# Source tidy of the hand-synchronised ViT-tower kernel: semaphore declarations, one PE transpose call and the constants table

A Trainium2 kernel in raw Bass, reviewed for correctness before it was run.

## The reference

~~~python
import numpy as np
import jax
import jax.numpy as jnp
def _softmax(x, axis=-1):
    return jax.nn.softmax(x, axis=axis)
def _gelu(x):
    return jax.nn.gelu(x, approximate=True)
def _silu(x):
    return jax.nn.silu(x)
def _sigmoid(x):
    return jax.nn.sigmoid(x)
def _layernorm(x, axis=-1, eps=1e-05):
    m = jnp.mean(x, axis=axis, keepdims=True)
    v = jnp.var(x, axis=axis, keepdims=True)
    return (x - m) / jnp.sqrt(v + eps)
def _scatter_add(tgt, idx, src, axis=0):
    return tgt.at[idx].add(src)
def _segment_sum(src, seg, n):
    return jax.ops.segment_sum(src, seg, n)
kernel_name = 'mk_vit_tower_d1_tok_img256_r4_21b163'
def setup_inputs(seed: int=0):
    np.random.seed(seed)
    _w = jnp.asarray
    def _rec_inputs():
        import jax
        import jax.numpy as jnp
        _rk = jax.random.key(seed)
        x = -0.000392918 + 0.999932 * jax.random.normal(jax.random.fold_in(_rk, 1), (8, 1, 128, 512), jnp.float32)
        return x
    x = _rec_inputs()
    def _L0_tok_setup():
        import jax, jax.numpy as jnp
        import numpy as np
        PATCH = 8
        EMBED = 64
        N_MELS = 128
        N_FRAMES = 512
        BATCH = 64
        NUM_PATCHES = N_MELS // PATCH * (N_FRAMES // PATCH)
        key = jax.random.key(seed)
        k1, k2, k3, k4 = jax.random.split(key, 4)
        x = jax.random.normal(k1, (BATCH, 1, N_MELS, N_FRAMES), dtype=jnp.float32)
        W = jax.random.normal(k2, (EMBED, PATCH * PATCH), dtype=jnp.float32) * (1.0 / np.sqrt(PATCH * PATCH))
        b = jax.random.normal(k3, (EMBED,), dtype=jnp.float32) * 0.01
        pos_embed = jax.random.normal(k4, (1, NUM_PATCHES, EMBED), dtype=jnp.float32) * 0.02
        return {'x': x, 'W': W, 'b': b, 'pos_embed': pos_embed}
    _L0_tok_all = _L0_tok_setup()
    _L0_tok_in = {k: v for k, v in _L0_tok_all.items() if k in ('W', 'b', 'pos_embed')}
    del _L0_tok_all
    def _L0_attn_setup():
        import jax, jax.numpy as jnp
        import numpy as np
        NUM_HEADS = 8
        def _to_heads(y, R, C, H, hd):
            y = y.reshape(R, C, H, hd).transpose(0, 2, 1, 3)
            y = jnp.transpose(y, (2, 1, 0, 3)).reshape(1, H, C, R * hd)
            return y
        def _reference_tuple_inner(x, Wq, bq, Wk, bk, Wv, bv):
            R, C, E = x.shape
            H = NUM_HEADS
            hd = E // H
            q = _to_heads(x @ Wq.T + bq, R, C, H, hd)
            k = _to_heads(x @ Wk.T + bk, R, C, H, hd)
            v = _to_heads(x @ Wv.T + bv, R, C, H, hd)
            d = q.shape[-1]
            q = jax.nn.softmax(q, axis=-1)
            k = jax.nn.softmax(k, axis=-2)
            q = q * jnp.asarray(float(d) ** 0.5, dtype=q.dtype)
            attn_weights = jnp.einsum('bhnd,bhmd->bhnm', q, k).sum(0)
            context = jnp.einsum('bhnd,bhne->bhde', k, v)
            out = jnp.einsum('bhnd,bhde->hbne', q, context)
            out = out.reshape(H, C, R, hd)
            out = jnp.transpose(out, (2, 1, 0, 3)).reshape(R, C, E)
            return (out, attn_weights)
        key = jax.random.key(seed)
        ks = jax.random.split(key, 7)
        R, C, E = (16, 512, 64)
        x = jax.random.normal(ks[0], (R, C, E), dtype=jnp.float32)
        s = 0.02
        Wq = jax.random.normal(ks[1], (E, E), dtype=jnp.float32) * s
        bq = jax.random.normal(ks[2], (E,), dtype=jnp.float32) * s
        Wk = jax.random.normal(ks[3], (E, E), dtype=jnp.float32) * s
        bk = jax.random.normal(ks[4], (E,), dtype=jnp.float32) * s
        Wv = jax.random.normal(ks[5], (E, E), dtype=jnp.float32) * s
        bv = jax.random.normal(ks[6], (E,), dtype=jnp.float32) * s
        return {'x': x, 'Wq': Wq, 'bq': bq, 'Wk': Wk, 'bk': bk, 'Wv': Wv, 'bv': bv}
    _L0_attn_all = _L0_attn_setup()
    _L0_attn_in = {k: v for k, v in _L0_attn_all.items() if k in ('Wq', 'bq', 'Wk', 'bk', 'Wv', 'bv')}
    del _L0_attn_all
    def _L0_ffn_setup():
        import jax, jax.numpy as jnp
        import numpy as np
        B, S, D, E, H, K = (4, 1024, 64, 8, 128, 2)
        key = jax.random.key(seed)
        ks = jax.random.split(key, 6)
        x = jax.random.normal(ks[0], (B, S, D), jnp.float32)
        Wg = jax.random.normal(ks[1], (D, E), jnp.float32) * 0.02
        bg = jnp.zeros((E,), jnp.float32)
        W1 = jax.random.normal(ks[2], (E, D, H), jnp.float32) * 0.02
        b1 = jnp.zeros((E, H), jnp.float32)
        W2 = jax.random.normal(ks[3], (E, H, D), jnp.float32) * 0.02
        b2 = jnp.zeros((E, D), jnp.float32)
        return {'x': x, 'Wg': Wg, 'bg': bg, 'W1': W1, 'b1': b1, 'W2': W2, 'b2': b2}
    _L0_ffn_all = _L0_ffn_setup()
    _L0_ffn_in = {k: v for k, v in _L0_ffn_all.items() if k in ('Wg', 'bg', 'W1', 'b1', 'W2', 'b2')}
    del _L0_ffn_all
    return {'x': x, 'L0_tok_W': _L0_tok_in['W'], 'L0_tok_b': _L0_tok_in['b'], 'L0_tok_pos_embed': _L0_tok_in['pos_embed'], 'L0_attn_Wq': _L0_attn_in['Wq'], 'L0_attn_bq': _L0_attn_in['bq'], 'L0_attn_Wk': _L0_attn_in['Wk'], 'L0_attn_bk': _L0_attn_in['bk'], 'L0_attn_Wv': _L0_attn_in['Wv'], 'L0_attn_bv': _L0_attn_in['bv'], 'L0_ffn_Wg': _L0_ffn_in['Wg'], 'L0_ffn_bg': _L0_ffn_in['bg'], 'L0_ffn_W1': _L0_ffn_in['W1'], 'L0_ffn_b1': _L0_ffn_in['b1'], 'L0_ffn_W2': _L0_ffn_in['W2'], 'L0_ffn_b2': _L0_ffn_in['b2']}
def reference(x, L0_tok_W, L0_tok_b, L0_tok_pos_embed, L0_attn_Wq, L0_attn_bq, L0_attn_Wk, L0_attn_bk, L0_attn_Wv, L0_attn_bv, L0_ffn_Wg, L0_ffn_bg, L0_ffn_W1, L0_ffn_b1, L0_ffn_W2, L0_ffn_b2):
    import jax
    import jax.numpy as jnp
    def _L0_tok_ref(x, W, b, pos_embed):
        import jax, jax.numpy as jnp
        import numpy as np
        PATCH = 8
        EMBED = 64
        N_MELS = 128
        N_FRAMES = 512
        BATCH = 64
        NUM_PATCHES = N_MELS // PATCH * (N_FRAMES // PATCH)
        B = x.shape[0]
        mp, fp = (N_MELS // PATCH, N_FRAMES // PATCH)
        xs = x[:, 0]
        patches = xs.reshape(B, mp, PATCH, fp, PATCH).transpose(0, 1, 3, 2, 4).reshape(B, mp * fp, PATCH * PATCH)
        emb = jnp.einsum('bnk,ek->bne', patches, W) + b
        return emb + pos_embed
    def _L0_attn_ref(x, Wq, bq, Wk, bk, Wv, bv):
        import jax, jax.numpy as jnp
        import numpy as np
        NUM_HEADS = 8
        def _to_heads(y, R, C, H, hd):
            y = y.reshape(R, C, H, hd).transpose(0, 2, 1, 3)
            y = jnp.transpose(y, (2, 1, 0, 3)).reshape(1, H, C, R * hd)
            return y
        def _reference_tuple_inner(x, Wq, bq, Wk, bk, Wv, bv):
            R, C, E = x.shape
            H = NUM_HEADS
            hd = E // H
            q = _to_heads(x @ Wq.T + bq, R, C, H, hd)
            k = _to_heads(x @ Wk.T + bk, R, C, H, hd)
            v = _to_heads(x @ Wv.T + bv, R, C, H, hd)
            d = q.shape[-1]
            q = jax.nn.softmax(q, axis=-1)
            k = jax.nn.softmax(k, axis=-2)
            q = q * jnp.asarray(float(d) ** 0.5, dtype=q.dtype)
            attn_weights = jnp.einsum('bhnd,bhmd->bhnm', q, k).sum(0)
            context = jnp.einsum('bhnd,bhne->bhde', k, v)
            out = jnp.einsum('bhnd,bhde->hbne', q, context)
            out = out.reshape(H, C, R, hd)
            out = jnp.transpose(out, (2, 1, 0, 3)).reshape(R, C, E)
            return (out, attn_weights)
        return _reference_tuple_inner(x, Wq, bq, Wk, bk, Wv, bv)[0]
    def _L0_ffn_ref(x, Wg, bg, W1, b1, W2, b2):
        import jax, jax.numpy as jnp
        import numpy as np
        B, S, D, E, H, K = (4, 1024, 64, 8, 128, 2)
        Bv, Sv, Dv = x.shape
        gate_scores = x @ Wg + bg
        _, idx = jax.lax.top_k(gate_scores, K)
        mask = jax.nn.one_hot(idx, E, dtype=x.dtype).sum(axis=-2)
        xf = x.reshape(-1, Dv)
        mf = mask.reshape(-1, E)
        h = jax.nn.gelu(jnp.einsum('td,edh->teh', xf, W1) + b1[None], approximate=False)
        y = jnp.einsum('teh,ehd->ted', h, W2) + b2[None]
        out = jnp.einsum('ted,te->td', y, mf)
        return out.reshape(Bv, Sv, Dv)
    h = _L0_tok_ref(x, L0_tok_W, L0_tok_b, L0_tok_pos_embed)
    h = h + _L0_attn_ref(_layernorm(h, axis=-1), L0_attn_Wq, L0_attn_bq, L0_attn_Wk, L0_attn_bk, L0_attn_Wv, L0_attn_bv)
    h = h + _L0_ffn_ref(_layernorm(h, axis=-1), L0_ffn_Wg, L0_ffn_bg, L0_ffn_W1, L0_ffn_b1, L0_ffn_W2, L0_ffn_b2)
    return h
_drawn_inputs = setup_inputs
def setup_inputs(seed=0):
    import zlib
    import numpy as np
    out = dict(_drawn_inputs(seed))
    spreads = {'L0_ffn_bg': (0.0, 0.1), 'L0_ffn_b1': (0.0, 0.539), 'L0_ffn_b2': (0.0, 0.1)}
    factors = {'L0_tok_b': 3.119,
     'L0_attn_Wq': 8.0,
     'L0_attn_bq': 53.809,
     'L0_attn_Wk': 8.0,
     'L0_attn_bk': 42.011}
    for name, (base, spread) in spreads.items():
        noise = np.random.default_rng([zlib.crc32(name.encode()), seed]).standard_normal(out[name].shape)
        drawn = base * np.exp(spread * noise) if base else spread * noise
        out[name] = jnp.asarray(drawn.astype(out[name].dtype))
    for name, factor in factors.items():
        out[name] = (out[name] * factor).astype(out[name].dtype)
    return out
~~~

## The kernel before

This version passed the check below.

Parts that the change does not touch are left out, as marked.

~~~python
from contextlib import ExitStack
import concourse.bass as bass
from concourse import mybir
F32 = mybir.dt.float32
F32R = mybir.dt.float32r
ALU = mybir.AluOpType
ACT = mybir.ActivationFunctionType
AX = mybir.AxisListType
P = 128
R = 8
C = 1024
E = 64
NH = 8
HD = E // NH
PATCH = 8
ROW = R * E
NX = 8
HID = 128
NG = 16
GT = 4
GW = GT * E
NM = 18
KM = E + NM
EPS = 1e-5
BIG = float(2 ** 100)
FAR = -3.0e38
# ... lines 27 to 34 left out
def kernel_body(nc, x, tok_w, tok_b, pos, wq, bq, wk, bk, wv, bv, wg, bg, w1, b1, w2, b2,
                          c_ident, c_rows, c_coef, c_prio, c_bias, out):
    h_dram = nc.dram_tensor("residual_by_patch", (C, ROW), F32, kind="Internal").ap()
    with ExitStack() as ctx:
        def sb(name, shape, dt=F32):
            return ctx.enter_context(nc.sbuf_tensor(name, shape, dt))
        def sem(name):
            return ctx.enter_context(nc.semaphore(name))
        ident = sb("ident", [P, P])
        w_rows = sb("w_rows", [E, 4, 2, E])
        w_bd = sb("w_bd", [P, 4, P])
# ... lines 46 to 55 left out
        gelu_first = sb("gelu_first", [P, 8])
        w1_raw = sb("w1_raw", [P, NX, HID])
        w1_hh = sb("w1_hh", [P, NX, HID], F32R)
        aug_raw = sb("aug_raw", [KM, NX * HID])
        aug_round = sb("aug_round", [KM, NX * HID], F32R)
        aug_part = sb("aug_part", [KM, NX * HID])
        w_aug = sb("w_aug", [KM, NX * HID], F32R)
        coef = sb("coef", [KM, 2])
        b2_raw = sb("b2_raw", [KM, 2 * E])
        b2_round = sb("b2_round", [KM, 2 * E], F32R)
        b2_aug = sb("b2_aug", [KM, 2 * E], F32R)
        w2_sb = sb("w2_sb", [HID, NX, E])
        wg_raw = sb("wg_raw", [P, NX])
        wg_hl = sb("wg_hl", [P, 2 * NX], F32R)
        bg_sb = sb("bg_sb", [P, NX])
        prio = sb("prio", [P, NX])
        x_sb = sb("x_sb", [P, 2, PATCH, 32, PATCH])
        x_pt = sb("x_pt", [P, 32, 2, PATCH, PATCH])
        pt = sb("pt", [P, 4, NH, P])
        posb = sb("posb", [P, NH, E])
        h_sb = sb("h_sb", [P, NH, ROW])
        xc = sb("xc", [P, NH, ROW])
        sq = x_sb[:].rearrange("p q k f w -> p (q k f w)").rearrange("p (g f) -> p g f", g=NH)
        s1 = sb("s1", [P, NH, R])
        mean = sb("mean", [P, NH, R])
        s2 = sb("s2", [P, NH, R])
        var = sb("var", [P, NH, R])
        rstd = sb("rstd", [P, NH, R])
        xn = xc
        xnt = x_pt[:].rearrange("p f q k w -> p (f q k w)").rearrange("p (g b c) -> p g b c", g=NH, b=4)
        kmax_h = sb("kmax_h", [P, 2, E])
        kmax = sb("kmax", [E, 2])
        kdiag = sb("kdiag", [E, E])
        kmax_all = sb("kmax_all", [P, E])
        kb = sb("kb", [P, 2, R, NH, HD])
        qb = sb("qb", [P, 2, R, NH, HD])
        eq = sb("eq", [P, 2, NH, E])
        ek = sb("ek", [P, 2, NH, E])
        vb = sb("vb", [P, 2, NH, E + 1])
        qmax = sb("qmax", [P, 2, NH])
        qsum = sb("qsum", [P, 2, NH])
        qinv = sb("qinv", [P, 2, NH])
        kinv = sb("kinv", [P, 2])
        ctx_bd = sb("ctx_bd", [P, 2, P])
        eqt = sb("eqt", [P, 2, 4, P])
        att = sb("att", [P, NH * R, E])
        h2 = sb("h2", [P, NH, R, E])
        xc2 = sb("xc2", [P, 2, GT, E])
        sq2 = sb("sq2", [P, 2, GT, E])
        s1b = sb("s1b", [P, 2, GT])
        s2b = sb("s2b", [P, 2, GT])
        var2 = sb("var2", [P, 2, GT])
        rstd2 = sb("rstd2", [P, 2, GT])
        xn2 = sb("xn2", [P, 2, GT, E])
        xhl = [sb(f"xhl{n}", [P, 512], F32R) for n in range(2)]
        xm = [sb(f"xm{n}", [KM, 512], F32R) for n in range(2)]
        score = sb("score", [P, GT, NX])
        score2 = sb("score2", [P, GT, NX])
        hit = sb("hit", [P, GT, NX])
        pick = sb("pick", [P, 2, GT, NX])
        best = sb("best", [P, 4, GT])
        mask = sb("mask", [P, 2, GT, 32])
        hid = sb("hid", [HID, 2, 2, 512])
        aug_minus = hid[0:KM].rearrange("k a b c -> k (a b c)")[:, 0:NX * HID]
        ys = sb("ys", [P, 2, 512])
        osum = sb("osum", [P, GT, E])
        o_sb = xc[:].rearrange("p g (t f) -> p (g t) f", t=2)
        ps = ctx.enter_context(nc.psum_tensor("ps", [P, 8, 512], F32))
        ld_ident, ld_w, ld_bias = sem("ld_ident"), sem("ld_w"), sem("ld_bias")
        ld_x = [[sem(f"ld_x{part}_{n}") for n in range(4)] for part in range(2)]
        x_ready = [sem("x_ready_left"), sem("x_ready_right")]
        ld_ffn, ld_qkb, ld_bv = sem("ld_ffn"), sem("ld_qkb"), sem("ld_bv")
        res_out, res_in = sem("res_out"), sem("res_in")
        stored = [sem("stored_even"), sem("stored_odd")]
        zeroed, wt_ps, wbd_ready, posb_ready = sem("zeroed"), sem("wt_ps"), sem("wbd_ready"), sem("posb_ready")
        pt_ps, pt_act, pt_dve = sem("pt_ps"), sem("pt_act"), sem("pt_dve")
        rounded, ffn_w_ready, biasr_ready = sem("rounded"), sem("ffn_w_ready"), sem("biasr_ready")
        bias_rounded = sem("bias_rounded")
        emb_ps, h_ready, xc_ready, sq_ready = sem("emb_ps"), sem("h_ready"), sem("xc_ready"), sem("sq_ready")
        s1_ready, s2_ready, kmax_ready, qsum_ready = sem("s1_ready"), sem("s2_ready"), sem("kmax_ready"), sem("qsum_ready")
        mean_ready, var_ready, rstd_ready = sem("mean_ready"), sem("var_ready"), sem("rstd_ready")
        xn_ready, xnt_ps, xnt_ready = sem("xn_ready"), sem("xnt_ps"), sem("xnt_ready")
        q_ps, qmax_ready, qsub_done, eq_ready = sem("q_ps"), sem("qmax_ready"), sem("qsub_done"), sem("eq_ready")
        eqt_ps, eqt_ready, qinv_ready = sem("eqt_ps"), sem("eqt_ready"), sem("qinv_ready")
        k_ps, kmaxh_ready, kmaxt_ps, kdiag_ready = sem("k_ps"), sem("kmaxh_ready"), sem("kmaxt_ps"), sem("kdiag_ready")
        kmaxb_ps, kmaxb_ready, ksub_done, ek_ready = sem("kmaxb_ps"), sem("kmaxb_ready"), sem("ksub_done"), sem("ek_ready")
        vbias_ready = sem("vbias_ready")
        v_ps, vb_ready, ctx_ps, kinv_ready, ctx_ready = sem("v_ps"), sem("vb_ready"), sem("ctx_ps"), sem("kinv_ready"), sem("ctx_ready")
        att_ps, att_ready = sem("att_ps"), sem("att_ready")
        xc2_ready, sq2_ready, var2_ready, rstd2_ready = sem("xc2_ready"), sem("sq2_ready"), sem("var2_ready"), sem("rstd2_ready")
        xn2_ready, xt_ps, xh_ready, xmx_ready = sem("xn2_ready"), sem("xt_ps"), sem("xh_ready"), sem("xmx_ready")
        xhl_ready, gate_ps, score_read, mask_ready = sem("xhl_ready"), sem("gate_ps"), sem("score_read"), sem("mask_ready")
        mask_ps, xmm_ready = sem("mask_ps"), sem("xmm_ready")
        up_ps, hid_ready, down_ps = sem("up_ps"), sem("hid_ready"), sem("down_ps")
        ys_ready, yt_ps, out_ready = sem("ys_ready"), sem("yt_ps"), sem("out_ready")
        dve_chain = sem("dve_chain")
        block = ctx.enter_context(nc.Block())
        STEPS = range(-2, NH - 1)
        LAST = NH - 1
        def at_block(stage, g):
            if 0 <= g < NH:
                stage(g)
        B_EMB, B_K, B_Q, B_V, B_KMAX, B_CTX, B_EQT, B_ATT = range(8)
        B_DOWN, B_T, B_GATE, B_YT = 4, 5, 6, 7
        def tiles(t, odd):
            return t.rearrange("k (t o c) -> k o t c", o=2, c=P)[:, odd]
        def tiles_ps(odd):
            return ps[odd * E:(odd + 1) * E, B_T, 0:2 * P].rearrange("k (t c) -> k t c", t=2)
        def load_x(eng, fh):
            images = x.rearrange("(q b) o (m p) c -> q (b o m) p c", q=2, p=PATCH)
            for part in range(2):
                for q in range(2):
                    at = fh * 256 + part * 128
                    eng.dma_start(x_sb[fh * 64:(fh + 1) * 64, q, :, part * 16:(part + 1) * 16, :]
                                  .rearrange("m p f w -> m p (f w)"),
                                  images[q, :, :, at:at + 128]).then_inc(ld_x[part][2 * fh + q], 16)
        def regroup_x(eng, copy, part, fh, q):
            at, f = slice(fh * 64, (fh + 1) * 64), slice(part * 16, (part + 1) * 16)
            eng.wait_ge(ld_x[part][2 * fh + q], 16)
            copy(x_pt[at, f, q].rearrange("m f p w -> m p f w"), x_sb[at, q, :, f]).then_inc(x_ready[part], 1)
        def patches_out(t):
            return (pt[:].rearrange("k b g (m a f) -> k f a (b g m)", m=2, a=2)[:, 4 * t:4 * t + 4],
                    ps[:, t, :].rearrange("k (f a c) -> k f a c", f=4, a=2))
        @block.sync
        def _(sp):
            sp.dma_start(ident[:], c_ident).then_inc(ld_ident, 16)
            load_x(sp, 0)
            sp.dma_start(tokb_sb[:], tok_b.partition_broadcast(P)).then_inc(ld_bias, 16)
            sp.dma_start(posb[:], pos[0].rearrange("(g c) e -> c g e", g=NH)).then_inc(ld_bias, 16)
            sp.wait_ge(zeroed, 2)
            for n, b in enumerate((bq, bk)):
                for row in range(2):
                    sp.dma_start(bias_raw[row:row + 1, n, :], b.rearrange("(a e) -> a e", a=1)).then_inc(ld_qkb, 16)
            sp.dma_start(bias_coef[:], c_bias).then_inc(ld_qkb, 16)
            sp.dma_start(bv_sb[:].rearrange("c h d -> c (h d)"), bv.partition_broadcast(P)).then_inc(ld_bv, 16)
            w1_in = w1.rearrange("x d h -> d x h")
            for half in range(2):
                sp.dma_start(w1_raw[half * E:(half + 1) * E], w1_in).then_inc(ld_ffn, 16)
            sp.dma_start(aug_raw[0:E].rearrange("d (x h) -> d x h", x=NX), w1_in).then_inc(ld_ffn, 16)
            sp.dma_start(aug_raw[E:E + 16], c_rows).then_inc(ld_ffn, 16)
            for n in range(2):
                sp.dma_start(aug_raw[E + 16 + n:E + 17 + n],
                             b1.rearrange("(a x) h -> a (x h)", a=1)).then_inc(ld_ffn, 16)
            for n in range(2):
                sp.dma_start(b2_raw[E + 8:E + 16, n * E:(n + 1) * E], b2).then_inc(ld_ffn, 16)
            sp.dma_start(coef[:], c_coef).then_inc(ld_ffn, 16)
            sp.dma_start(w2_sb[:], w2.rearrange("x h d -> h x d")).then_inc(ld_ffn, 16)
            for half in range(2):
                sp.dma_start(wg_raw[half * E:(half + 1) * E], wg).then_inc(ld_ffn, 16)
            sp.dma_start(bg_sb[:], bg.partition_broadcast(P)).then_inc(ld_ffn, 16)
            sp.dma_start(prio[:], c_prio).then_inc(ld_ffn, 16)
            res_rows = h_dram.rearrange("(g c) f -> g c f", g=NH)
            with sp.Fori(0, NH) as g:
                sp.wait_ge(h_ready, g + 1)
                sp.dma_start(res_rows[g], h_sb[:, g, :]).then_inc(res_out, 16)
            sp.wait_ge(res_out, 16 * NH)
            sp.dma_start(h2[:].rearrange("a j r e -> a (j r e)"),
                         h_dram.rearrange("(a j) f -> a (j f)", j=8)).then_inc(res_in, 16)
            out_v = out.rearrange("r (a j) e -> j a r e", j=8)
            with sp.Fori(0, NG // 2) as j:
                for half in range(2):
                    sp.wait_ge(out_ready, 2 * j + half + 1)
# ... lines 218 to 222 left out
        def _(pool):
# ... lines 224 to 248 left out
            def values_bias(g):
                pool.wait_ge(vb_ready, g + 1)
                if g == 0:
                    pool.wait_ge(ld_bv, 16)
# ... lines 253 to 270 left out
            def norm2(u, p, first=False):
                pool.wait_ge(var2_ready, u + 1)
                nc.gpsimd.tensor_tensor(rstd2[:, p], var2[:, p], minus_half[:, 0:GT], ALU.pow)\
                    .then_inc(rstd2_ready, 1)
                pool.wait_ge(rstd2_ready, u + 1)
                if not first:
                    pool.wait_ge(xt_ps, u - 1)
# ... lines 278 to 301 left out
        def _(act):
# ... lines 303 to 324 left out
            def values(g):
                act.wait_ge(v_ps, g + 1)
                nc.scalar.activation(vb[:, g % 2, :, 0:E].rearrange("c h (r d) -> c r h d", r=R),
                                     ps[:, B_V, :].rearrange("c (r h d) -> c r h d", r=R, h=NH), ACT.Copy)\
                    .then_inc(vb_ready, 1)
            def exp_keys(g):
                act.wait_ge(ksub_done, g + 1)
                nc.scalar.activation(ek[:, g % 2].rearrange("c h (r d) -> c r h d", r=R), kb[:, g % 2], ACT.Exp)\
                    .then_inc(ek_ready, 1)
            def context_scaled(g):
                act.wait_ge(kinv_ready, g + 1)
                for half in (slice(0, E), slice(E, P)):
                    nc.scalar.activation(ctx_bd[half, g % 2, half], ps[half, B_CTX, 0:E], ACT.Copy,
                                         scale=kinv[half, g % 2:g % 2 + 1]).then_inc(ctx_ready, 1)
            def queries_copy(g):
                act.wait_ge(eqt_ps, g + 1)
                nc.scalar.activation(eqt[:, g % 2].rearrange("k b c -> k (b c)"), ps[:, B_EQT, :], ACT.Copy)\
                    .then_inc(eqt_ready, 1)
            for s in STEPS:
# ... lines 344 to 355 left out
                if s == 4:
                    nc.scalar.activation(aug_part[:], aug_raw[:], ACT.Copy, scale=coef[:, 0:1]).then_inc(rounded, 1)
                    nc.scalar.activation(b2_round[:], b2_raw[:], ACT.Copy).then_inc(rounded, 1)
                    nc.scalar.activation(wg_hl[:, 0:NX], wg_raw[:], ACT.Copy).then_inc(rounded, 1)
                    act.wait_ge(rounded, 2)
                    nc.scalar.activation(aug_minus, aug_round[:].bitcast(F32), ACT.Copy, scale=coef[:, 1:2])\
                        .then_inc(rounded, 1)
            keys_max_copy(LAST)
# ... lines 364 to 369 left out
            def squares(u, p):
                act.wait_ge(xc2_ready, u + 1)
                nc.scalar.activation(sq2[:, p], xc2[:, p], ACT.Square).then_inc(sq2_ready, 1)
            def tokens_high(u, p):
                act.wait_ge(xt_ps, u + 1)
# ... lines 375 to 415 left out
        def _(dve):
# ... lines 417 to 426 left out
            for t in range(0, 8, 2):
                dve.wait_ge(pt_ps, t + 1)
                dst, src = patches_out(t)
                nc.vector.tensor_copy(dst, src).then_inc(pt_dve, 1)
            def rows(t, g):
                return t[:, g, :].rearrange("c (r e) -> c r e", r=R)
            def embed(g):
                dve.wait_ge(emb_ps, g + 1)
                nc.vector.tensor_tensor(rows(h_sb, g), rows(ps, B_EMB),
                                        posb[:, g, :].unsqueeze(1).to_broadcast([P, R, E]), ALU.add)\
                    .then_inc(h_ready, 1)
            def sum1(g):
                dve.wait_ge(h_ready, g + 1)
                nc.vector.tensor_reduce(s1[:, g, :], rows(h_sb, g), AX.X, ALU.add).then_inc(s1_ready, 1)
            def mean1(g):
                dve.wait_ge(s1_ready, g + 1)
                if g < 2:
                    nc.vector.scalar_tensor_tensor(out=rows(xc, g), in0=s1[:, g, :].unsqueeze(2).to_broadcast([P, R, E]),
                                                   scalar=-1.0 / E, in1=rows(h_sb, g), op0=ALU.mult, op1=ALU.add)\
                        .then_inc(xc_ready, 1)
                else:
                    nc.vector.tensor_scalar(mean[:, g, :], s1[:, g, :], 1.0 / E, None, ALU.mult)\
                        .then_inc(mean_ready, 1)
            def squares_sum(g):
                dve.wait_ge(sq_ready, g + 1)
                nc.vector.tensor_reduce(s2[:, g, :], rows(sq, g), AX.X, ALU.add).then_inc(s2_ready, 1)
            def variance(g):
                dve.wait_ge(s2_ready, g + 1)
                nc.vector.tensor_scalar(var[:, g, :], s2[:, g, :], 1.0 / E, EPS, ALU.mult, ALU.add)\
                    .then_inc(var_ready, 1)
            def bank(b):
                return ps[:, b, :].rearrange("c (r h d) -> c r h d", r=R, h=NH)
            def queries_max(g):
                dve.wait_ge(q_ps, g + 1)
# ... lines 461 to 476 left out
            def keys_diagonal(g):
                dve.wait_ge(kmax_ready, g + 1)
                nc.vector.tensor_scalar(kdiag[:], ident[0:E, 0:E], kmax[:, g % 2:g % 2 + 1], None, ALU.mult)\
                    .then_inc(kdiag_ready, 1)
            def keys_minus_max(g):
# ... lines 482 to 485 left out
            def keys_inverse(g):
                dve.wait_ge(ctx_ps, g + 1)
                nc.vector.reciprocal(kinv[:, g % 2:g % 2 + 1], ps[:, B_CTX, E:E + 1]).then_inc(kinv_ready, 1)
            def queries_sum(g):
                dve.wait_ge(eq_ready, g + 1)
# ... lines 491 to 550 left out
            def slab(u):
                return h2[:].rearrange("a j r e -> a (j r) e")[:, bass.ds(u * GT, GT), :]
            def centre(u, p):
                chain.link(nc.vector.tensor_tensor(slab(u), slab(u), att[:, bass.ds(u * GT, GT), :], ALU.add))
                dve.nop(nofuse=True)
                chain.link(nc.vector.tensor_reduce(s1b[:, p], slab(u), AX.X, ALU.add))
                nc.vector.scalar_tensor_tensor(out=xc2[:, p], in0=s1b[:, p].unsqueeze(2).to_broadcast([P, GT, E]),
                                               scalar=-1.0 / E, in1=slab(u), op0=ALU.mult, op1=ALU.add)\
                    .then_inc(xc2_ready, 1)
            def variance2(u, p):
                dve.wait_ge(sq2_ready, u + 1)
                chain.link(nc.vector.tensor_reduce(s2b[:, p], sq2[:, p], AX.X, ALU.add))
                nc.vector.tensor_scalar(var2[:, p], s2b[:, p], 1.0 / E, EPS, ALU.mult, ALU.add)\
                    .then_inc(var2_ready, 1)
            def split_tokens(u, p):
                for odd in range(2):
                    dve.wait_ge(xh_ready, 2 * u + odd + 1)
                    nc.vector.tensor_tensor(tiles(xhl[p][E:P], odd), tiles_ps(odd),
                                            tiles(xhl[p][0:E], odd).bitcast(F32), ALU.subtract).then_inc(xhl_ready, 1)
            def spread(t):
                return t.unsqueeze(2).to_broadcast([P, GT, NX])
            def top_one(scores, b, n):
                chain.link(nc.vector.tensor_reduce(best[:, 2 * n], scores[:], AX.X, ALU.max))
                chain.link(nc.vector.tensor_tensor(hit[:], scores[:], spread(best[:, 2 * n]), ALU.is_equal))
                chain.link(nc.vector.tensor_tensor(hit[:], hit[:], prio[:].unsqueeze(1).to_broadcast([P, GT, NX]),
                                                   ALU.mult))
                chain.link(nc.vector.tensor_reduce(best[:, 2 * n + 1], hit[:], AX.X, ALU.max))
                chain.link(nc.vector.tensor_tensor(pick[:, n], hit[:], spread(best[:, 2 * n + 1]), ALU.is_equal))
            def route(u, p):
                dve.wait_ge(gate_ps, u + 1)
                gates = ps[:, B_GATE, 0:GT * 2 * NX].rearrange("c (t w x) -> c t w x", t=GT, w=2)
                chain.link(nc.vector.tensor_tensor(score[:], gates[:, :, 0], bg_sb[:].unsqueeze(1)
# ... lines 583 to 589 left out
                nc.vector.tensor_scalar(mask[:, p, :, 0:NX], mask[:, p, :, NX:2 * NX], -1.0, 1.0, ALU.mult, ALU.add)\
                    .then_inc(mask_ready, 1)
            def experts_copy(u, p):
                dve.wait_ge(down_ps, 4 * u + 4)
                nc.vector.tensor_copy(ys[:, p], ps[:, B_DOWN, :]).then_inc(ys_ready, 1)
            def result(u, p):
                dve.wait_ge(yt_ps, u + 1)
                yt = ps[:, B_YT, :].rearrange("c (t y) -> c t y", t=GT)
                chain.link(nc.vector.tensor_tensor(osum[:], yt[:, :, 0:E], slab(u), ALU.add))
                nc.vector.tensor_tensor(o_sb[:, u, :].rearrange("a (r e) -> a r e", r=GT), yt[:, :, E:2 * E],
                                        osum[:], ALU.add).then_inc(out_ready, 1)
            def group(u, p, done=True, prep=True, norm=True, split=True):
                if prep and split:
                    dve.wait_ge(up_ps, 4 * u)
                    split_tokens(u + 1, 1 - p)
                if done:
                    experts_copy(u - 1, 1 - p)
                if prep:
                    route(u + 1, 1 - p)
                if norm:
                    centre(u + 3, 1 - p)
                if done:
                    result(u - 1, 1 - p)
                if norm:
                    variance2(u + 3, 1 - p)
            dve.wait_ge(res_in, 16)
            dve.wait_ge(att_ready, NH)
            centre(0, 0)
            variance2(0, 0)
            attended_rest()
            centre(1, 1)
            variance2(1, 1)
            split_tokens(0, 0)
            route(0, 0)
            split_tokens(1, 1)
            dve.wait_ge(att_ready, NH + 1)
            centre(2, 0)
            variance2(2, 0)
            group(0, 0, done=False, split=False)
            base, before = chain.value, chain.links
            with dve.Fori(0, 6) as i:
                chain.value = base + i * (2 * 18)
                group(2 * i + 1, 1)
                group(2 * i + 2, 0)
                assert chain.links - before == 2 * 18
            chain.value = base + 12 * 18
            group(13, 1, norm=False)
            group(14, 0, norm=False)
            group(15, 1, prep=False, norm=False)
            experts_copy(15, 1)
            result(15, 1)
        @block.tensor
        def _(pe):
            def keep_clock(n, bank):
                for _ in range(n):
                    nc.tensor.transpose(ps[:, bank, 384:512], ident[:], ident[:])
            pe.wait_ge(ld_ident, 16)
            keep_clock(20, 7)
            pe.wait_ge(ld_w, 16 * 4)
            for n in range(4):
                mm = nc.tensor.transpose(ps[:, 7, n * E:(n + 1) * E],
                                         w_rows[:, n].rearrange("o a e -> o (a e)"), ident[0:E, 0:E])
            mm.then_inc(wt_ps, 1)
            for t in range(8):
                if t == 0:
                    keep_clock(8, 0)
                if t % 4 == 0:
                    pe.wait_ge(x_ready[t // 4], 4)
                if t == 7:
                    pe.wait_ge(wbd_ready, 2)
                for f in range(4):
                    mm = nc.tensor.transpose(ps[:, t, f * P:(f + 1) * P], x_pt[:, 4 * t + f].rearrange("m q p w -> m (q p w)"), ident[:])
                mm.then_inc(pt_ps, 1)
            pe.wait_ge(pt_act, 4)
            pe.wait_ge(pt_dve, 4)
            def embed(g):
                if g:
                    pe.wait_ge(h_ready, g)
                    if g >= 2:
                        pe.wait_ge(xnt_ready, g - 1)
                for b in range(4):
                    mm = nc.tensor.matmul(ps[:, B_EMB, :].rearrange("c (q b e) -> c b q e", q=2, b=4)[:, b],
                                          pt[:, b, g, :], w_bd[:, 0, :], start=True, stop=True)
                mm.then_inc(emb_ps, 1)
            def transpose_tokens(g):
                pe.wait_ge(xn_ready, g + 1)
                pe.wait_ge(h_ready, min(g + 2, NH))
                if g:
                    pe.wait_ge(xnt_ready, g)
                for b in range(4):
                    mm = nc.tensor.transpose(ps[:, B_EMB, b * P:(b + 1) * P], xn[:, g, b * P:(b + 1) * P], ident[:])
                mm.then_inc(xnt_ps, 1)
            def project(g, bank, n, done, bias=True):
                if bias:
                    nc.tensor.matmul(ps[:, bank, :], bias_sel[:],
                                     bias_rows[:, n - 1, :].unsqueeze(1).to_broadcast([P, R, E]),
                                     start=True, stop=False, skip_group_check=True)
                for b in range(4):
                    mm = nc.tensor.matmul(ps[:, bank, b * P:(b + 1) * P], xnt[:, g, b, :], w_bd[:, n, :],
                                          start=not bias, stop=(not bias or b == 3), skip_group_check=True)
                mm.then_inc(done, 1)
            def project_queries(g):
                pe.wait_ge(xnt_ready, g + 1)
                if g:
                    pe.wait_ge(qsub_done, g)
                project(g, B_Q, 1, q_ps)
            def project_keys(g):
                pe.wait_ge(xnt_ready, g + 1)
                if g:
                    pe.wait_ge(ksub_done, g)
                project(g, B_K, 2, k_ps)
            def project_values(g):
                if g:
                    pe.wait_ge(vb_ready, g)
                project(g, B_V, 3, v_ps, bias=False)
            def keys_max(g):
                pe.wait_ge(kmaxh_ready, g + 1)
                if g:
                    pe.wait_ge(kmaxb_ready, g)
                nc.tensor.transpose(ps[0:E, B_KMAX, 0:P], kmax_h[:, g % 2], ident[:]).then_inc(kmaxt_ps, 1)
            def keys_max_spread(g):
                pe.wait_ge(kdiag_ready, g + 1)
                nc.tensor.matmul(ps[:, B_KMAX, P:P + E], ones_row[:], kdiag[:], start=True, stop=True)\
                    .then_inc(kmaxb_ps, 1)
            def transpose_queries(g):
                pe.wait_ge(eq_ready, g + 1)
                if g:
                    pe.wait_ge(eqt_ready, g)
                for n in range(4):
                    mm = nc.tensor.transpose(ps[:, B_EQT, n * P:(n + 1) * P],
                                             eq[:, g % 2, 2 * n:2 * n + 2, :].rearrange("c h f -> c (h f)"), ident[:])
                mm.then_inc(eqt_ps, 1)
            def context(g):
                pe.wait_ge(ek_ready, g + 1)
                pe.wait_ge(vbias_ready, g + 1)
                if g:
                    pe.wait_ge(ctx_ready, 2 * g)
                for h in range(NH):
                    for half in range(2):
                        mm = nc.tensor.matmul(ps[half * E:(half + 1) * E, B_CTX, 0:E + 1], ek[:, g % 2, h, :],
                                              vb[:, g % 2, h, :], start=(h == 0), stop=(h == NH - 1))
                mm.then_inc(ctx_ps, 1)
            def attend(g):
                pe.wait_ge(eqt_ready, g + 1)
                pe.wait_ge(ctx_ready, 2 * (g + 1))
                if g == LAST:
                    pe.wait_ge(qsub_done, NH)
                elif g:
                    pe.wait_ge(att_ready, g)
                for n in range(4):
                    bank = B_ATT if g < LAST else B_EMB if n else B_Q
                    mm = nc.tensor.matmul(ps[:, bank, n * P:(n + 1) * P], eqt[:, g % 2, n, :], ctx_bd[:, g % 2, :],
                                          start=True, stop=True)
                    if n == 3 or (n == 0 and g == LAST):
                        mm.then_inc(att_ps, 1)
            for s in STEPS:
                if s == 0:
# ... lines 747 to 770 left out
            def transpose2(u, p):
                pe.wait_ge(xn2_ready, u + 1)
                pe.nop(nofuse=True)
                for t in range(2):
                    mm = nc.tensor.transpose(ps[:, B_T, t * P:(t + 1) * P],
                                             xn2[:, p, 2 * t:2 * t + 2, :].rearrange("a t e -> a (t e)"), ident[:])
                mm.then_inc(xt_ps, 1)
            def gate(u, p):
                pe.wait_ge(xhl_ready, 2 * u + 2)
                for t in range(GT):
                    mm = nc.tensor.matmul(ps[:, B_GATE, t * 2 * NX:(t + 1) * 2 * NX], xhl[p][:, t * P:(t + 1) * P],
                                          wg_hl[:], start=True, stop=True)
                mm.then_inc(gate_ps, 1)
            def transpose_mask(u, p):
                pe.wait_ge(mask_ready, u + 1)
                nc.tensor.transpose(ps[:, B_GATE, 0:P], mask[:, p].rearrange("a t m -> a (t m)"), ident[:])\
                    .then_inc(mask_ps, 1)
            def up(u, p, pair, wait_bank=True):
                if wait_bank:
                    pe.wait_ge(hid_ready, 4 * u + pair - 1)
                for k in range(2):
                    e = 2 * pair + k
                    bank = 2 * (pair % 2) + k
                    nc.tensor.matmul(ps[:, bank, :], w1_hh[:, e, :], xhl[p][:], start=True, stop=False)
                    mm = nc.tensor.matmul(ps[:, bank, :], w_aug[:, e * HID:(e + 1) * HID], xm[p][:],
                                          start=False, stop=True)
                mm.then_inc(up_ps, 1)
            def down(u, pair):
                pe.wait_ge(hid_ready, 4 * u + pair + 1)
                for k in range(2):
                    mm = nc.tensor.matmul(ps[k * E:(k + 1) * E, B_DOWN, :], w2_sb[:, 2 * pair + k, :],
                                          hid[:, pair % 2, k, :], start=False, stop=(pair == 3),
                                          skip_group_check=True)
                mm.then_inc(down_ps, 1)
            def down_bias(u, p):
                nc.tensor.matmul(ps[:, B_DOWN, :], b2_aug[:], xm[p][:], start=True, stop=False,
                                 skip_group_check=True)
            def transpose_result(u, p):
                pe.wait_ge(ys_ready, u + 1)
                for t in range(GT):
                    mm = nc.tensor.transpose(ps[:, B_YT, t * P:(t + 1) * P], ys[:, p, t * P:(t + 1) * P], ident[:])
                mm.then_inc(yt_ps, 1)
            def group(u, p, first=False, prep=True):
                if prep and not first:
                    pe.wait_ge(xhl_ready, 2 * u + 2)
                    transpose2(u + 1, 1 - p)
                pe.wait_ge(xmx_ready, u + 1)
                pe.wait_ge(xmm_ready, u + 1)
                up(u, p, 0, not first)
                if not first:
                    down(u - 1, 3)
                if prep:
                    gate(u + 1, 1 - p)
                up(u, p, 1, not first)
                if not first:
                    pe.wait_ge(ys_ready, u)
                down_bias(u, p)
                down(u, 0)
                up(u, p, 2)
                down(u, 1)
                if not first:
                    transpose_result(u - 1, 1 - p)
                if prep:
                    transpose_mask(u + 1, 1 - p)
                up(u, p, 3)
                down(u, 2)
            keep_clock(35, B_CTX)
            pe.wait_ge(att_ready, NH + 1)
            pe.wait_ge(ffn_w_ready, 4)
            transpose2(0, 0)
            keep_clock(5, B_YT)
            gate(0, 0)
            transpose2(1, 1)
            keep_clock(26, B_YT)
            transpose_mask(0, 0)
            group(0, 0, first=True)
            with pe.Fori(0, 6) as i:
                group(2 * i + 1, 1)
                group(2 * i + 2, 0)
            group(13, 1)
            group(14, 0)
            group(15, 1, prep=False)
            down(15, 3)
            transpose_result(15, 1)
_INS = ['x', 'L0_tok_W', 'L0_tok_b', 'L0_tok_pos_embed', 'L0_attn_Wq', 'L0_attn_bq', 'L0_attn_Wk', 'L0_attn_bk',
        'L0_attn_Wv', 'L0_attn_bv', 'L0_ffn_Wg', 'L0_ffn_bg', 'L0_ffn_W1', 'L0_ffn_b1', 'L0_ffn_W2', 'L0_ffn_b2']
def _constants(np):
    rows = np.zeros((16, NX, HID), np.float32)
    for e in range(NX):
        rows[e, e, :] = -BIG
    coef = np.zeros((KM, 2), np.float32)
    coef[0:E] = (1.0, -1.0)
    coef[E:E + 16] = (1.0, 0.0)
    coef[E + 16] = (0.0, 1.0)
    coef[E + 17] = (1.0, -1.0)
    prio = np.tile(np.arange(NX, 0, -1, dtype=np.float32), (P, 1))
    bias = np.zeros((P, 2), np.float32)
    bias[0] = (0.0, 1.0)
    bias[1] = (1.0, -1.0)
    return {"ident": np.eye(P, dtype=np.float32), "rows": rows.reshape(16, NX * HID), "coef": coef, "prio": prio, "bias": bias}
def kernel(**inputs):
    import numpy as _np
    import concourse.bacc as _bacc
    from concourse import mybir as _mybir
    from concourse.bass_utils import run_bass_kernel_spmd as _run
    nc = _bacc.Bacc("TRN2", target_bir_lowering=False, num_devices=1)
    arrays, args = {}, []
    for name in _INS:
        a = _np.ascontiguousarray(inputs[name])
        arrays[f"in_{name}_dram"] = a
        args.append(nc.dram_tensor(f"in_{name}_dram", a.shape, _mybir.dt.from_np(a.dtype), kind="ExternalInput").ap())
    for name, a in _constants(_np).items():
        arrays[f"const_{name}_dram"] = a
        args.append(nc.dram_tensor(f"const_{name}_dram", a.shape, _mybir.dt.from_np(a.dtype), kind="ExternalInput").ap())
    args.append(nc.dram_tensor("out_0_dram", (R, C, E), _mybir.dt.float32, kind="ExternalOutput").ap())
    kernel_body(nc, *args)
    r = _run(nc, [arrays], core_ids=[0])
    return r.results[0]["out_0_dram"]
~~~

## The change

The edit cleans up the source without altering the program it emits. Long semaphore declaration lines are split, the semaphore `score_read` is dropped from the router group as unused, and two other long lines are wrapped: the patch transpose on the tensor engine and the dictionary returned by `_constants`. Every engine's instruction stream, wait value and buffer stays as it was in the version that passed.

~~~diff
--- before.py
+++ after.py
@@ -139,13 +139,15 @@
         eqt_ps, eqt_ready, qinv_ready = sem("eqt_ps"), sem("eqt_ready"), sem("qinv_ready")
         k_ps, kmaxh_ready, kmaxt_ps, kdiag_ready = sem("k_ps"), sem("kmaxh_ready"), sem("kmaxt_ps"), sem("kdiag_ready")
         kmaxb_ps, kmaxb_ready, ksub_done, ek_ready = sem("kmaxb_ps"), sem("kmaxb_ready"), sem("ksub_done"), sem("ek_ready")
         vbias_ready = sem("vbias_ready")
-        v_ps, vb_ready, ctx_ps, kinv_ready, ctx_ready = sem("v_ps"), sem("vb_ready"), sem("ctx_ps"), sem("kinv_ready"), sem("ctx_ready")
+        v_ps, vb_ready, ctx_ps = sem("v_ps"), sem("vb_ready"), sem("ctx_ps")
+        kinv_ready, ctx_ready = sem("kinv_ready"), sem("ctx_ready")
         att_ps, att_ready = sem("att_ps"), sem("att_ready")
-        xc2_ready, sq2_ready, var2_ready, rstd2_ready = sem("xc2_ready"), sem("sq2_ready"), sem("var2_ready"), sem("rstd2_ready")
+        xc2_ready, sq2_ready = sem("xc2_ready"), sem("sq2_ready")
+        var2_ready, rstd2_ready = sem("var2_ready"), sem("rstd2_ready")
         xn2_ready, xt_ps, xh_ready, xmx_ready = sem("xn2_ready"), sem("xt_ps"), sem("xh_ready"), sem("xmx_ready")
-        xhl_ready, gate_ps, score_read, mask_ready = sem("xhl_ready"), sem("gate_ps"), sem("score_read"), sem("mask_ready")
+        xhl_ready, gate_ps, mask_ready = sem("xhl_ready"), sem("gate_ps"), sem("mask_ready")
         mask_ps, xmm_ready = sem("mask_ps"), sem("xmm_ready")
         up_ps, hid_ready, down_ps = sem("up_ps"), sem("hid_ready"), sem("down_ps")
         ys_ready, yt_ps, out_ready = sem("ys_ready"), sem("yt_ps"), sem("out_ready")
         dve_chain = sem("dve_chain")
@@ -657,9 +659,10 @@
                     pe.wait_ge(x_ready[t // 4], 4)
                 if t == 7:
                     pe.wait_ge(wbd_ready, 2)
                 for f in range(4):
-                    mm = nc.tensor.transpose(ps[:, t, f * P:(f + 1) * P], x_pt[:, 4 * t + f].rearrange("m q p w -> m (q p w)"), ident[:])
+                    mm = nc.tensor.transpose(ps[:, t, f * P:(f + 1) * P],
+                                             x_pt[:, 4 * t + f].rearrange("m q p w -> m (q p w)"), ident[:])
                 mm.then_inc(pt_ps, 1)
             pe.wait_ge(pt_act, 4)
             pe.wait_ge(pt_dve, 4)
             def embed(g):
@@ -866,9 +869,10 @@
     prio = np.tile(np.arange(NX, 0, -1, dtype=np.float32), (P, 1))
     bias = np.zeros((P, 2), np.float32)
     bias[0] = (0.0, 1.0)
     bias[1] = (1.0, -1.0)
-    return {"ident": np.eye(P, dtype=np.float32), "rows": rows.reshape(16, NX * HID), "coef": coef, "prio": prio, "bias": bias}
+    return {"ident": np.eye(P, dtype=np.float32), "rows": rows.reshape(16, NX * HID), "coef": coef,
+            "prio": prio, "bias": bias}
 def kernel(**inputs):
     import numpy as _np
     import concourse.bacc as _bacc
     from concourse import mybir as _mybir
~~~

## The check

The check is the build for the chip, then a run in the instruction-level simulator with its race detector on. The run must end, and the outputs must be finite and agree with the reference within bounds. The ways it can end:

A. it passes
B. a data race: two accesses to the same memory (SBUF, PSUM or DRAM) that nothing orders, a PSUM bank conflict among them
C. a semaphore race: a wait that different increments can meet, or an increment or clear that is not ordered with a wait and can change what the wait sees
D. deadlock or hang: instructions wait on each other for ever, whether the build finds the cycle, the simulator stops, or the run times out
E. NaN or inf turns up in an output or on the way
F. wrong values: finite, but they differ from the reference by more than the check allows
G. a read of memory that was never written or still holds another tile's data, or an access out of bounds
H. the build refuses the kernel: no space, an operand or instruction that the hardware rules do not allow, or a check of the builder such as low-precision accumulation
I. the chip stops the program with an error

## The review, before the run

The earlier version passed the same check, so the question is whether any hunk changes what is emitted.

**Semaphore declarations.** `v_ps, vb_ready, ctx_ps` and `kinv_ready, ctx_ready` hold the same five names, in the same order and with the same strings, as the old single line. `xc2_ready, sq2_ready` and `var2_ready, rstd2_ready` likewise hold the same four. No name is bound to another name's string. The only difference is that `score_read` is gone. By my count the listing declares 89 semaphores before and 88 after, below the 256 on the core that the Trainium skill's overview gives, of which some are reserved. Later semaphores may take another hardware index, but all uses go through the Python names.

**Is `score_read` used?** This place deserves the least trust. A remaining use would raise a NameError while the kernel is built. No visible line uses the name, but parts of `route`, the Pool stream and the ACT stream are not shown. The best evidence is the link count in the DVE loop, which asserts `chain.links - before == 2 * 18`.
- Outside `route`, one group has 2 links in `centre`, 1 in `variance2` and 1 in `result`, so `route` must hold 14.
- The first score add and two `top_one` calls of 5 give 11.
- The hidden lines 583 to 589 therefore hold 3 more links. A second gate half, the masking of the first pick and the sum of the picks would fill them.

Those reads of the gate bank are thus ordered by `dve_chain`, and nothing there needs a separate signal.

**Would B_GATE need that signal?** `gate(u)` writes columns 0:64 of bank 6, and DVE reads them after `dve.wait_ge(gate_ps, u + 1)`. The next writer is `transpose_mask(u)`, behind `pe.wait_ge(mask_ready, u + 1)`. `mask_ready` is incremented by the last op of `route`, after the linked score reads, so it already covers that write-after-read. The following `gate(u + 1)` comes in `group(u)` after `pe.wait_ge(xmm_ready, u + 1)`, which by its name and place marks the evacuation of the transposed mask. A `score_read` wait would add nothing, which fits a leftover declaration. Had some wait on it mattered and been removed, that removal would appear in the diff; no `wait_ge` or `then_inc` line is touched.

**PE transpose.** The wrapped call keeps the output `ps[:, t, f * P:(f + 1) * P]`, the input `x_pt[:, 4 * t + f]` with the same rearrange, and `ident[:]`. It remains inside `for f in range(4)`, and `mm.then_inc(pt_ps, 1)` remains outside it. `pt_ps` still climbs once per t, to 8, and DVE's wait of `t + 1` on even t still matches.

**Constants.** The dictionary keeps the keys in the order ident, rows, coef, prio, bias. `kernel` appends the arguments by iterating over it, and that order matches `c_ident, c_rows, c_coef, c_prio, c_bias`. Values and shapes are unchanged.

**Other checks.**
- Loop counts: `chain.value = base + i * (2 * 18)` and `base + 12 * 18` are untouched, so dynamic waits keep their values.
- Aliases such as `sq` on `x_sb`, `xnt` on `x_pt`, `o_sb` on `xc` and `aug_minus` on `hid` are unchanged, and so is their ordering.
- PSUM: no bank number, start flag or stop flag changes. The bias-first groups in `project` and `down_bias` are as they were.
- Space and dtypes: no tensor is added or resized.
- Numerics: the arithmetic is identical, so the result should match the earlier one.
- Syntax: the continuation lines sit inside open parentheses or braces, and the indentation of the enclosing blocks is kept.

The one way to fail is a hidden use of the dropped name, and the earlier structure argues against it.

Chances: A 0.95, B 0.01, C 0.005, D 0.005, E 0.002, F 0.005, G 0.002, H 0.02, I 0.001.

Forecast: A

## The result

The version passed the check.

## Which parts matter

Each of these was run through the same check:

- the change without its part at lines 143 to 147 (from `v_ps, vb_ready, ctx_ps, kinv_ready, ctx_ready = sem("v_ps"), sem("vb_r`) of the kernel before: passed the check
- the change without its part at lines 661 to 661 (from `mm = nc.tensor.transpose(ps[:, t, f * P:(f + 1) * P], x_pt[:, 4 * t + `) of the kernel before: passed the check
- the change without its part at lines 870 to 870 (from `return {"ident": np.eye(P, dtype=np.float32), "rows": rows.reshape(16,`) of the kernel before: passed the check

## Why

The change alters how the source is written and removes one semaphore. It passes because no printed hunk touches an instruction's operands, a wait value, an increment, a bank or a buffer.

**The dropped semaphore.** The old line bound `xhl_ready, gate_ps, score_read, mask_ready`; the new one binds three names. The risk was a remaining use, which would raise a NameError when the kernel body runs. The pass settles this for every line that ran: the body was executed without that name. The run without the declarations part keeps `score_read` declared and also passes. Declared or absent, the verdict is the same.

The gate bank does not need it, as the surrounding code shows. `gate` writes columns 0:64 of bank 6, since `GT * 2 * NX` is 64, and ends with `mm.then_inc(gate_ps, 1)`. `route` starts behind `dve.wait_ge(gate_ps, u + 1)`. The next writer of the bank is `transpose_mask`, behind `pe.wait_ge(mask_ready, u + 1)`, and `mask_ready` is raised by the last vector instruction of `route`. The printed read of the bank is passed to `chain.link`, ahead of that instruction. The next `gate` call stands in `group` after `pe.wait_ge(xmm_ready, u + 1)`. Deleting the `mask_ready` wait instead would have let the transpose write the bank under the vector engine's reads (not run).

**The split declarations.** The five names of the first line and the four of the `xc2_ready` line keep their order and strings. Exchanging two strings would only rename two distinct semaphores (not run). Losing a name that is used, such as `kinv_ready`, would stop the build (not run). The count falls from 89 to 88, below the 256 on the core that the Trainium skill's overview gives, of which some are reserved.

**The wrapped transpose.** The call keeps its output slice, input and identity, and `mm.then_inc(pt_ps, 1)` stays outside `for f in range(4)`. So `pt_ps` rises once per `t`, to 8, and the vector engine's wait of `t + 1` means that all four transposes into that bank are done. Had the increment moved inside the loop, `pt_ps` would reach 1 after the first transpose of bank 0. The copy could then read the bank while the other three were still being written (not run). The run with this part left out passes too.

**The constants.** `kernel` appends arguments in dictionary order, so ident, rows, coef, prio, bias must match `c_ident, c_rows, c_coef, c_prio, c_bias`. The wrap keeps that order. Exchanging coef and prio would hand an 82 by 2 array to a copy into a 128 by 8 tensor, and the reverse (not run). The run with this part left out passes.

**Not settled.** The runs report pass or fail only. They do not show that the emitted instruction streams are identical, or which hardware indices the semaphores after the dropped one received. They also do not show why the dropped name was once declared.

## On a chip

The change adds no new exposure on a chip that the printed code reveals, so what was open for the earlier version stays open; no chip run is shown. The Trainium skill's PSUM page says that two engines on the same bank and quadrant at once raise an error, and that a wrong accumulation flag gives wrong numbers silently, so the real timing of the bank hand-overs and the groups marked `skip_group_check=True` still want a run against the reference.

## The review in hindsight

The forecast was right. The deciding steps were the name-by-name comparison of the declarations and the remark that "no `wait_ge` or `then_inc` line is touched". Checking that the increment of `pt_ps` stays outside the inner loop, and that the dictionary order feeds the argument list, closed the other two hunks. The counts of 89 and 88 semaphores hold.

One argument was weaker than it was made to look. The review used the assertion of `2 * 18` links to argue that `score_read` was unused. That assertion counts calls to `chain.link`; it says nothing about whether some instruction also waits on or raises another semaphore. The count of 14 links for `route` follows from it, but the conclusion about the name does not. The next argument was sounder, though it shows that the semaphore is not needed there rather than that no hidden line names it: `mask_ready` already orders the printed gate read before the next write to the bank. The review rightly called this the place of least trust and put the largest share of its residual chance, 0.02 of 0.05, on a build failure, which is where a remaining use would have appeared.

## What to carry to other kernels

For a tidy-up of a hand-synchronised kernel, compare each rebound name with its old binding, and check that every increment keeps its loop level. When a semaphore is removed, first look for any remaining use, then name the other semaphore that orders the same buffer. Where a dictionary or list feeds arguments by position, check its order against the parameter list. An assertion that counts links on one semaphore does not show whether another is used.
